# A change to a kernel

A Trainium2 kernel in Tile for eight cores. Each change is traced through the code before it is run; then its result is given, and at the end why.

## The inputs

From the reference program:

~~~python
kernel_name = 'mk_conv_preact_d2_conv_nchw256_746050'
~~~

The reference program's inputs, by name, type and shape, before any split over the cores:

~~~text
x: bfloat16 [8, 256, 128, 128]
L0_conv_Wp: bfloat16 [512, 256]
L0_conv_bp: bfloat16 [512]
L0_conv_Wm: bfloat16 [256, 256]
L0_conv_bm: bfloat16 [256]
L0_conv_alpha: bfloat16 [1]
L0_conv_beta: bfloat16 [1]
L1_conv_w1: bfloat16 [16, 256]
L1_conv_w2: bfloat16 [256, 16]
~~~

## The kernel

This version passes the check below.

~~~python
import numpy as np
from concourse import mybir
import concourse.bass as bass
from concourse.libnrt import get_dma_mask_from_physical, PhysicalAddress, logical_to_physical_core_id
BF = mybir.dt.bfloat16
F32 = mybir.dt.float32
ACTF = mybir.ActivationFunctionType
ALU = mybir.AluOpType
AX = mybir.AxisListType
NARM = 128
def input_shard_spec():
    return {"x": (None, None, ("core_a", "core_b"), "hbm")}
def _phys(arm, rank):
    tgt = arm.logical - arm.logical % 8 + rank
    return logical_to_physical_core_id(tgt, 0 if NARM == 128 else arm.logical // 128, trn_type="TRN2")
def _route(arm, rank):
    dst = logical_to_physical_core_id(arm.logical - arm.logical % 8 + rank, 0, trn_type="TRN2")
    pa = PhysicalAddress.from_phys(dst, node_id=arm.node_id_4)
    return pa, get_dma_mask_from_physical(arm.pa.phys, dst)
def _send(cc, arm, targets, src, sem):
    dsts = []
    for rank, ap in targets:
        pa, mask = _route(arm, rank)
        dsts.append(bass.Dst(ap, rid=pa.rid, pnc=pa.pnc, write_sem=sem.sem if hasattr(sem, "sem") else sem))
    cc.remote_dma_fused([bass.RemoteDMATransfer(dma_engine_mask=mask, src=src, dsts=dsts)])
def kernel(tc, ins, outs):
    from contextlib import ExitStack
    nc = tc.nc
    x, Wp, bp, Wm, bm = (ins[k] for k in ("x", "L0_conv_Wp", "L0_conv_bp", "L0_conv_Wm", "L0_conv_bm"))
    alpha, beta, w1, w2 = (ins[k] for k in ("L0_conv_alpha", "L0_conv_beta", "L1_conv_w1", "L1_conv_w2"))
    out = outs[0]
    NI = 8
    V, A, P, G = nc.vector, nc.scalar, nc.tensor, nc.gpsimd
    groups = [list(range(8))]
    pid = nc.sync.partition_id()
    is0 = nc.sync.snap(pid == 0)
    with ExitStack() as es:
        def pool(name, bufs):
            return es.enter_context(tc.sbuf_pool(name=name, bufs=bufs))
        def ppool(name, bufs):
            return es.enter_context(tc.psum_pool(name=name, bufs=bufs))
        const = pool("const", 1)
        xp = pool("xp", 5)
        ro_p = pool("ro", 2)
        yp_p = pool("yp", 2)
        sq_p = pool("sq", 2)
        bt_p = pool("bt", 7)
        oh_p = pool("oh", 5)
        land_p = pool("land", 3)
        w = pool("w", 2)
        u = pool("u", 1)
        sm = pool("sm", 2)
        ps_sim = ppool("ps_sim", 2)
        ps_bt = ppool("ps_bt", 2)
        ps_mm = ppool("ps_mm", 2)
        ps_ag = ppool("ps_ag", 1)
        ps_s = ppool("ps_s", 1)
        nc.scalar.preload_act_table_set("natural_log_exp_and_others")
        eyeb_np = np.eye(128, dtype=np.float32)
        grp_np = np.kron(np.eye(16), np.ones((8, 8))).astype(np.float32)
        b32_np = np.kron(np.eye(4), np.ones((32, 32))).astype(np.float32)
        cmask_np = np.zeros((128, 2, 2), np.float32)
        for pch in range(128):
            cmask_np[pch, (pch // 32) // 2, (pch // 32) % 2] = 1
        par_np = np.zeros((128, 4), np.float32)
        par_np[0::2, 0] = 1
        par_np[1::2, 1] = 1
        par_np[:, 2:4] = -par_np[:, 0:2]
        ex_np = np.zeros((128, 128), np.float32)
        ex_np[0:16] = grp_np[0:128:8]
        cst = np.concatenate([eyeb_np, grp_np, b32_np, cmask_np.reshape(128, 4), par_np, ex_np], axis=1)
        cst_sb = const.tile([128, 520], F32, name="cst_sb")
        nc.sync.dma_start(out=cst_sb[:], in_=nc.inline_tensor(cst, name="cst_all")[:, :])
        idf = cst_sb[:, 0:128]
        grp = cst_sb[:, 128:256]
        cmask = cst_sb[:, 384:388].rearrange("p (a b) -> p a b", a=2)
        exp16 = cst_sb[0:16, 392:520]
        par = cst_sb[:, 388:392]
        idb = const.tile([128, 128], BF, name="idb")
        V.tensor_copy(out=idb[:], in_=idf)
        b32 = const.tile([128, 128], BF, name="b32")
        V.tensor_copy(out=b32[:], in_=cst_sb[:, 256:384])
        dm = const.tile([128, 2], F32, name="dm")
        dg_np = np.zeros((8, 2), np.float32)
        for r in range(8):
            if r % 2 == r // 4:
                dg_np[r, (r // 2) % 2] = 1
        dgt = nc.inline_tensor(dg_np, name="dgt")
        nc.sync.dma_start(out=dm[:], in_=dgt[bass.ds(pid, 1), :].to_broadcast([128, 2]))
        pv_ = nc.vector.partition_id()
        hb = nc.vector.snap(pv_ % 2)
        hg = nc.gpsimd.snap(nc.gpsimd.partition_id() % 2)
        stg = land_p.tile([128, 7, 1024], BF, name="land")
        wst = stg[:, 0, 0:1024].rearrange("p (g c) -> p g c", g=4)
        nc.scalar.dma_start(out=wst, in_=Wp.rearrange("(g p) c -> p g c", p=128))
        wmst = stg[:, 1, 0:512].rearrange("p (g c) -> p g c", g=2)
        nc.scalar.dma_start(out=wmst, in_=Wm.rearrange("(g p) c -> p g c", p=128))
        w1st = stg[0:16, 2, 0:256]
        nc.scalar.dma_start(out=w1st, in_=w1[:, :])
        w2st = stg[:, 3, 0:32].rearrange("p (g c) -> p g c", g=2)
        nc.scalar.dma_start(out=w2st, in_=w2.rearrange("(g p) c -> p g c", p=128))
        bst = const.tile([128, 2], BF, name="bst")
        nc.scalar.dma_start(out=bst[:], in_=bm.rearrange("(g p) -> p g", p=128))
        bpp_st = const.tile([128, 2], BF, name="bpp_st")
        for fc in range(8):
            nc.scalar.dma_start(out=bpp_st[32 * (fc % 4):32 * (fc % 4) + 32, fc // 4:fc // 4 + 1],
                                in_=bp[64 * fc:64 * fc + 32].rearrange("(p o) -> p o", o=1))
        bpv_st = stg[:, 4, 0:512]
        nc.scalar.dma_start(out=bpv_st, in_=bp.rearrange("(o d) -> o d", o=1).to_broadcast([128, 512]))
        ab_st = const.tile([128, 2], BF, name="ab_st")
        nc.scalar.dma_start(out=ab_st[:, 0:1], in_=alpha.rearrange("(o f) -> o f", o=1).to_broadcast([128, 1]))
        nc.scalar.dma_start(out=ab_st[:, 1:2], in_=beta.rearrange("(o f) -> o f", o=1).to_broadcast([128, 1]))
        bmc = const.tile([128, 2], F32, name="bmc")
        V.tensor_copy(out=bmc[:], in_=bst[:])
        bpp = const.tile([128, 2], F32, name="bpp")
        V.tensor_copy(out=bpp[:], in_=bpp_st[:])
        bpv = const.tile([128, 4, 32], F32, name="bpv")
        bpv5 = bpv_st.rearrange("p (g f t j) -> p g f t j", g=4, f=2, t=2)
        V.tensor_scalar(out=bpv[:], in0=bpv5[:, :, 0, 1, :], scalar1=par[:, 0:1], scalar2=None, op0=ALU.mult)
        V.scalar_tensor_tensor(out=bpv[:], in0=bpv5[:, :, 1, 1, :], scalar=par[:, 1:2], in1=bpv[:], op0=ALU.mult, op1=ALU.add)
        abf = const.tile([128, 2], F32, name="abf")
        V.tensor_copy(out=abf[:], in_=ab_st[:])
        WpT = const.tile([128, 2, 2, 8, 32], BF, name="WpT")
        for g in range(4):
            pt = ps_bt.tile([128, 4, 128], BF, name="bt_ps")
            for a in range(2):
                P.transpose(pt[:, a, :], wst[:, g, 128 * a:128 * a + 128], idb[:])
            for a in range(2):
                for t in range(2):
                    V.tensor_copy(out=WpT[:, a, t, 2 * g:2 * g + 2, :],
                                  in_=pt[:, a, :].rearrange("p (f t j) -> p t f j", f=2, t=2)[:, t])
        WmT = const.tile([128, 2, 256], BF, name="WmT")
        for a in range(2):
            pt = ps_bt.tile([128, 4, 128], BF, name="bt_ps")
            for g in range(2):
                P.transpose(pt[:, g, :], wmst[:, g, 128 * a:128 * a + 128], idb[:])
            V.tensor_copy(out=WmT[:, a, :], in_=pt[:, 0:2, :].rearrange("p g d -> p (g d)"))
        w1T = const.tile([128, 2, 16], F32, name="w1T")
        w2T = const.tile([16, 2, 128], F32, name="w2T")
        pt = ps_bt.tile([128, 4, 128], BF, name="bt_ps")
        for a in range(2):
            P.transpose(pt[:, a, 0:16], w1st[:, 128 * a:128 * a + 128], idb[0:16, 0:16])
            P.transpose(pt[0:16, 2 + a, :], w2st[:, a, :], idb[:])
        V.tensor_copy(out=w1T[:], in_=pt[:, 0:2, 0:16])
        V.tensor_copy(out=w2T[:], in_=pt[0:16, 2:4, :])
        YV, CVS = [], []
        for i in range(5):
            t_ = const.tile([128, 2, 8, 33], BF, name=f"yv{i}")
            G.memset(t_[:, :, :, 32:33], 1.0)
            YV.append(t_)
        for i in range(2):
            t_ = const.tile([128, 4, 33], F32, name=f"cvs{i}")
            G.memset(t_[:, :, 32:33], 1.0)
            CVS.append(t_)
        Tbds = []
        for i in range(2):
            tb = const.tile([128, 4, 2, 32], BF, name=f"tbd{i}")
            G.memset(tb[:], 0.0)
            Tbds.append(tb)
        lnk = const.tile([128, 1], F32, name="lnk")
        V.memset(lnk[:], 10 * float(np.log(2.0)))
        S = {}
        NPIX = 1.0 / (8 * 128 * 128)
        def group_stats(mean, src4, r_):
            V.tensor_scalar(out=mean, in0=src4[:, 0:2], scalar1=NPIX, scalar2=None, op0=ALU.mult)
            t2 = sm.tile([128, 2], F32, name="gs_t2")
            V.scalar_tensor_tensor(out=t2[:], in0=mean, scalar=-1.0, in1=mean, op0=ALU.mult, op1=ALU.mult)
            V.scalar_tensor_tensor(out=t2[:], in0=src4[:, 2:4], scalar=NPIX, in1=t2[:], op0=ALU.mult, op1=ALU.add)
            V.tensor_scalar(out=t2[:], in0=t2[:], scalar1=0.0, scalar2=1e-5, op0=ALU.max, op1=ALU.add)
            A.activation(t2[:], t2[:], ACTF.Ln)
            A.activation(r_, t2[:], ACTF.Exp, scale=-0.5)
        ev = {}
        def at(slot, phase, fn, *args):
            ev.setdefault((slot, phase), []).append((fn, args))
        def load(n):
            d = S[n] = {}
            xt = d["xt"] = xp.tile([128, 2, 2, 1024], BF, name="xt")
            for a in range(2):
                nc.sync.dma_start(out=xt[:, :, a, :], in_=x[n, 128 * a:128 * a + 128].rearrange("p (k h) w -> p k (h w)", k=2))
        def px(n, a, b, ln=512):
            o = b * ln
            return S[n]["xt"][:, o // 1024, a, o % 1024:o % 1024 + ln]
        def p_pool(n, a):
            d = S[n]
            xt = d["xt"]
            if a == 0:
                d["own"] = w.tile([128, 64], F32, name="own")
                d["st1"] = sm.tile([128, 4], F32, name="st1")
            t1 = d["t1", a] = sq_p.tile([128, 4, 256], F32, name="v1a", tag="sq")
            for k in range(2):
                xa = xt[:, k, a, :].rearrange("p (h f) -> p h f", h=2)
                G.tensor_tensor(out=t1[:, 2 * k:2 * k + 2], in0=xa[:, :, 0:256], in1=xa[:, :, 256:512], op=ALU.add)
            G.tensor_tensor(out=t1[:, :, 0:128], in0=t1[:, :, 0:128], in1=t1[:, :, 128:256], op=ALU.add)
            G.tensor_tensor(out=t1[:, :, 0:64], in0=t1[:, :, 0:64], in1=t1[:, :, 64:128], op=ALU.add)
            A.activation(junk[:].rearrange("p (k f) -> p k f", k=2), xt[:, :, a, :], ACTF.Square, accum_out=d["st1"][:, 2 + a:3 + a])
        def p_red(n, a):
            d = S[n]
            V.tensor_reduce(out=d["own"][:, 32 * a:32 * a + 32].rearrange("p (g b) -> p g b", g=4),
                            in_=d.pop(("t1", a))[:, :, 0:64].rearrange("p g (b e) -> p g b e", e=8), axis=AX.X, op=ALU.add)
        def p_stat(n):
            d = S[n]
            own, st = d["own"], d["st1"]
            V.tensor_reduce(out=st[:, 0:2], in_=own[:].rearrange("p (a b) -> p a b", a=2), axis=AX.X, op=ALU.add)
            pss = ps_s.tile([128, 512], F32, name="small")
            P.matmul(pss[0:4, 0:16], lhsT=st[:], rhs=grp[:, 0:128:8], start=True, stop=True)
            pay = d["pay1"] = sm.tile([4, 16], F32, name="pay1")
            V.tensor_copy(out=pay[:], in_=pss[0:4, 0:16])
        def r1(n):
            d = S[n]
            pss = ps_s.tile([128, 512], F32, name="small")
            for R in range(8):
                P.matmul(pss[0:16, 0:4], lhsT=d["every"][:, R, :], rhs=idf[0:4, 0:4], start=(R == 0), stop=(R == 7))
            s4g = d["s4g"] = sm.tile([16, 4], F32, name="s4g")
            V.tensor_copy(out=s4g[:], in_=pss[0:16, 0:4])
            pb = d["pb"] = u.tile([128, 2, 64], BF, name="pb")
            V.tensor_scalar(out=pb[:].rearrange("p a (m s) -> p a m s", m=2), in0=d["pl"][:].rearrange("p m (a s) -> p a m s", a=2), scalar1=1.0 / 64, scalar2=None, op0=ALU.mult)
        def r2(n):
            d = S[n]
            pss = ps_s.tile([128, 512], F32, name="small")
            P.matmul(pss[:, 0:4], lhsT=exp16, rhs=d["s4g"][:], start=True, stop=True)
            s4 = sm.tile([128, 4], F32, name="s4")
            V.tensor_copy(out=s4[:], in_=pss[:, 0:4])
            mean = sm.tile([128, 2], F32, name="mean1")
            rr = d["rr"] = sm.tile([128, 2], F32, name="rr1")
            group_stats(mean[:], s4[:], rr[:])
            mm = d["mm"] = sm.tile([128, 2, 2], BF, name="mm")
            V.tensor_copy(out=mm[:, 0, :], in_=mean[:])
            V.tensor_tensor(out=mm[:, 1, :], in0=mean[:], in1=mm[:, 0, :], op=ALU.subtract)
        def r3(n):
            d = S[n]
            Ws = d["Ws"] = w.tile([128, 2, 512], BF, name="Ws")
            for a in range(2):
                V.tensor_scalar(out=Ws[:, a, :], in0=WpT[:, a].rearrange("p t f j -> p (t f j)"), scalar1=d["rr"][:, a:a + 1], scalar2=None, op0=ALU.mult)
        def r4(n):
            d = S[n]
            Ws, mm, pb = d["Ws"], d["mm"], d["pb"]
            psb = ps_s.tile([128, 512], F32, name="small")
            for g in range(2):
                for a in range(2):
                    P.matmul(psb[:, 2 * g:2 * g + 2], lhsT=Ws[:, a, 128 * g:128 * g + 128], rhs=mm[:, :, a], start=(a == 0 and g == 0), stop=(a == 1), skip_group_check=True)
            for h in range(2):
                for a in range(2):
                    P.matmul(psb[:, 256:512], lhsT=mm[:, h, a:a + 1].to_broadcast([128, 128]), rhs=Ws[:, a, 256:512], start=False, stop=(h == 1 and a == 1), skip_group_check=True)
            bpc = d["bpc"] = sm.tile([128, 2], F32, name="bpc")
            pb2 = psb[:, 0:4].rearrange("p (g h) -> p g h", g=2)
            V.tensor_tensor(out=bpc[:], in0=bpp[:], in1=pb2[:, :, 0], op=ALU.subtract)
            V.tensor_tensor(out=bpc[:], in0=bpc[:], in1=pb2[:, :, 1], op=ALU.subtract)
            bsel = d["bsel"] = w.tile([128, 4, 32], F32, name="bsel")
            pv = psb[:, 256:512].rearrange("p (g f j) -> p g f j", g=4, f=2)
            V.scalar_tensor_tensor(out=bsel[:], in0=pv[:, :, 0, :], scalar=par[:, 2:3], in1=bpv[:], op0=ALU.mult, op1=ALU.add)
            V.scalar_tensor_tensor(out=bsel[:], in0=pv[:, :, 1, :], scalar=par[:, 3:4], in1=bsel[:], op0=ALU.mult, op1=ALU.add)
        def r5(n):
            d = S[n]
            Ws, bpc, pb = d["Ws"], d["bpc"], d["pb"]
            psc = ps_s.tile([128, 512], F32, name="small")
            for g in range(2):
                for a in range(2):
                    P.matmul(psc[:, 64 * g:64 * g + 64], lhsT=Ws[:, a, 128 * g:128 * g + 128], rhs=pb[:, a],
                             start=(a == 0 and g == 0), stop=(a == 1), skip_group_check=True)
            cp = d["cp"] = u.tile([128, 128], F32, name="cp")
            csq = d["csq"] = u.tile([128, 128], BF, name="csq")
            for g in range(2):
                A.activation(cp[:, 64 * g:64 * g + 64], psc[:, 64 * g:64 * g + 64], ACTF.Identity, bias=bpc[:, g:g + 1])
                A.activation(csq[:, 64 * g:64 * g + 64], psc[:, 64 * g:64 * g + 64], ACTF.Square, bias=bpc[:, g:g + 1])
            pbd = d["pbd"] = u.tile([128, 2, 64, 2], BF, name="pbd")
            V.tensor_copy(out=pbd[:], in_=pb[:].rearrange("p a (s o) -> p a s o", o=1).to_broadcast([128, 2, 64, 2]))
        def r6(n):
            d = S[n]
            psn = ps_s.tile([128, 512], F32, name="small")
            P.matmul(psn[:, 0:128], lhsT=b32[:], rhs=d["csq"][:], start=True, stop=True)
            cn = d["cn"] = u.tile([128, 128], F32, name="cn")
            V.tensor_scalar(out=cn[:], in0=psn[:, 0:128], scalar1=1e-24, scalar2=float(2.0 ** 20), op0=ALU.max, op1=ALU.mult)
            A.activation(cn[:], cn[:], ACTF.Ln)
            A.activation(cn[:], cn[:], ACTF.Exp, scale=-0.5, bias=lnk[:])
        def r7(n):
            d = S[n]
            cn, cp = d["cn"], d["cp"]
            V.scalar_tensor_tensor(out=cn[:], in0=cn[:], scalar=abf[:, 0:1], in1=cp[:], op0=ALU.mult, op1=ALU.mult)
            cbd = d["cbd"] = w.tile([128, 2, 2, 64, 2], BF, name="cbd")
            for m in range(2):
                for fp in range(2):
                    A.activation(cbd[:, :, m, :, fp], cn[:].rearrange("p (g s) -> p g s", g=2), ACTF.Copy, scale=cmask[:, m, fp:fp + 1])
        def r8(n):
            d = S[n]
            pbd, Ws = d["pbd"], d["Ws"]
            psv = ps_s.tile([128, 512], F32, name="small")
            for a in range(2):
                P.matmul(psv[:, 0:256], lhsT=pbd[:, a].rearrange("p s o -> p (s o)"), rhs=Ws[:, a, 256:512], start=(a == 0), stop=(a == 1))
            cvs = d["cvs"] = CVS[n % 2]
            pv4 = psv[:, 0:256].rearrange("p (g f j) -> p g f j", g=4, f=2)
            A.activation(cvs[:, :, 0:32], pv4[:, :, 0, :], ACTF.Copy, scale=par[:, 0:1])
            V.scalar_tensor_tensor(out=cvs[:, :, 0:32], in0=pv4[:, :, 1, :], scalar=par[:, 1:2], in1=cvs[:, :, 0:32], op0=ALU.mult, op1=ALU.add)
        def yconv(n, b, g):
            d = S[n]
            if b % 2 == 0 and g == 0:
                d["yp", b // 2] = yp_p.tile([128, 2, 1024], BF, name="yp")
            if g == 0:
                d["ysq", b] = sq_p.tile([128, 2, 512], BF, name="ysq")
            yp, ysq = d["yp", b // 2], d["ysq", b]
            pm = ps_mm.tile([128, 512], F32, name="mm")
            for a in range(2):
                P.matmul(pm[:], lhsT=d["Ws"][:, a, 128 * g:128 * g + 128], rhs=px(n, a, b), start=(a == 0), stop=(a == 1))
            sl = slice(512 * (b % 2), 512 * (b % 2) + 512)
            A.activation(yp[:, g, sl], pm[:], ACTF.Identity, bias=d["bpc"][:, g:g + 1])
            if g == 0:
                V.tensor_tensor(out=ysq[:, g, :], in0=yp[:, g, sl], in1=yp[:, g, sl], op=ALU.mult)
            else:
                A.activation(ysq[:, g, :], pm[:], ACTF.Square, bias=d["bpc"][:, g:g + 1])
        def norm(n, b):
            d = S[n]
            ysq = d.pop(("ysq", b))
            psq = ps_s.tile([128, 512], F32, name="small")
            for q in range(4):
                for g in range(2):
                    P.matmul(psq[:, 8 * q + 4 * g:8 * q + 4 * g + 4], lhsT=ysq[:, g, 128 * q:128 * q + 128], rhs=b32[:, 0:128:32], start=(q == 0 and g == 0), stop=True, skip_group_check=True)
            inv = d["inv", b] = sm.tile([128, 32], F32, name="inv")
            V.tensor_scalar(out=inv[:], in0=psq[:, 0:32], scalar1=1e-24, scalar2=float(2.0 ** 20), op0=ALU.max, op1=ALU.mult)
            A.activation(inv[:], inv[:], ACTF.Ln)
            A.activation(inv[:], inv[:], ACTF.Exp, scale=-0.5, bias=lnk[:])
        def sim(n, t):
            d = S[n]
            q = t % 8
            pq = d["sim", t] = ps_sim.tile([128, 512], F32, name="sim")
            for g in range(2):
                P.matmul(pq[:, 256 * g:256 * g + 256], lhsT=d["yp", t // 8][:, g, 128 * q:128 * q + 128], rhs=d["cbd"][:, g].rearrange("p a s b -> p (a s b)"),
                         start=(g == 0), stop=True, skip_group_check=True)
        def maxeq(n, t):
            d = S[n]
            pq = d.pop(("sim", t))
            if t % 4 == 0:
                d["mx", t // 4] = sm.tile([128, 32], F32, name="mx")
            if t % 2 == 0:
                d["oh", t // 2] = oh_p.tile([128, 2, 512], BF, name="oh")
            mx, oh = d["mx", t // 4], d["oh", t // 2]
            j = 8 * (t % 4)
            V.tensor_reduce(out=mx[:, j:j + 8].rearrange("p (g f) -> p g f", f=2), in_=pq[:].rearrange("p (g s f) -> p g f s", g=4, f=2), axis=AX.X, op=ALU.max)
            mxb = mx[:, j:j + 8].rearrange("p (g o f) -> p g o f", g=4, o=1).to_broadcast([128, 4, 64, 2])
            V.tensor_tensor(out=oh[:, t % 2].rearrange("p (g s f) -> p g s f", g=4, f=2), in0=pq[:].rearrange("p (g s f) -> p g s f", g=4, f=2), in1=mxb, op=ALU.is_equal)
        def yval(n, pr):
            d = S[n]
            yv = d["yv", pr] = YV[(8 * n + pr) % 5]
            pm = ps_mm.tile([128, 512], F32, name="mm")
            for qq in range(2):
                for a in range(2):
                    P.matmul(pm[:, 256 * qq:256 * qq + 256], lhsT=px(n, a, 2 * pr + qq, 128), rhs=d["Ws"][:, a, 256:512],
                             start=(qq == 0 and a == 0), stop=(a == 1), skip_group_check=True)
            A.copy(out=yv[:, :, :, 0:32].rearrange("p t f j -> p (t f) j"), in_=pm[:].rearrange("p (f j) -> p f j", j=32))
        def z1(n, b):
            d = S[n]
            z = d["z", b] = sm.tile([128, 32], F32, name="z")
            V.tensor_tensor(out=z[:], in0=d.pop(("mx", b))[:], in1=d.pop(("inv", b))[:], op=ALU.mult)
            V.tensor_scalar(out=z[:], in0=z[:], scalar1=abf[:, 1:2], scalar2=-80.0, op0=ALU.add, op1=ALU.max)
            A.activation(z[:], z[:], ACTF.Exp, scale=-1.0)
        def z2(n, b):
            d = S[n]
            z = d.pop(("z", b))
            mv = d["mv", b] = sm.tile([128, 32], BF, name="mv")
            V.tensor_scalar(out=z[:], in0=z[:], scalar1=1.0, scalar2=None, op0=ALU.add)
            with nc.allow_low_precision("bf16 weights"):
                V.reciprocal(out=mv[:], in_=z[:])
        def mul(n, pr):
            d = S[n]
            mv = d["mv", pr // 2]
            t2 = pr % 2
            E_ = V
            mvb = mv[:, 16 * t2:16 * t2 + 16].rearrange("p (g o f) -> p g o f", g=8, o=1).to_broadcast([128, 8, 64, 2])
            ov = d["oh", pr][:].rearrange("p t (g s f) -> p (t g) s f", g=4, f=2)
            E_.tensor_tensor(out=ov, in0=ov, in1=mvb, op=ALU.mult)
        def scat(n, t):
            d = S[n]
            pr = t // 2
            if t == 0:
                d["pag"] = ps_ag.tile([128, 4, 66], F32, name="pag")
            if t % 2 == 0:
                d["pbt"] = ps_bt.tile([128, 8, 128], BF, name="bt_ps")
            if t % 4 == 0:
                d["BT", t // 4] = bt_p.tile([128, 4, 512], BF, name="BT")
            pag, pbt, oh, yv = d["pag"], d["pbt"], d["oh", pr], d["yv", pr]
            for g in range(4):
                lw = oh[:, t % 2, 128 * g:128 * g + 128]
                P.matmul(pag[:, g, :], lhsT=lw, rhs=yv[:, t % 2, 2 * g:2 * g + 2, :].rearrange("p f j -> p (f j)"),
                         start=(t == 0 and g == 0), stop=(t == 15), skip_group_check=True)
                P.transpose(pbt[:, 2 * g + t % 2, :], lw, idb[:])
            if t % 2 == 1:
                d.pop(("oh", pr)), d.pop(("yv", pr))
                BT = d["BT", t // 4]
                A.copy(out=BT[:, :, 256 * (pr % 2):256 * (pr % 2) + 256], in_=pbt[:].rearrange("p (g t) l -> p g (t l)", g=4))
            if t == 15:
                part = d["part"] = u.tile([128, 4, 33], F32, name="part")
                V.tensor_scalar(out=part[:], in0=pag[:, :, 0:33], scalar1=par[:, 0:1], scalar2=None, op0=ALU.mult)
                V.scalar_tensor_tensor(out=part[:], in0=pag[:, :, 33:66], scalar=par[:, 1:2], in1=part[:], op0=ALU.mult, op1=ALU.add)
        def d1(n):
            d = S[n]
            part, l2, cvs = d["part"], d["l2"], d["cvs"]
            tot = d["tot"] = u.tile([128, 4, 33], F32, name="tot")
            V.tensor_tensor(out=tot[:], in0=part[:], in1=cvs[:], op=ALU.add)
            V.tensor_tensor(out=tot[:], in0=tot[:], in1=l2[:], op=ALU.add)
            rc = sm.tile([128, 4], F32, name="rc")
            V.reciprocal(out=rc[:], in_=tot[:, :, 32])
            V.tensor_tensor(out=tot[:, :, 0:32], in0=tot[:, :, 0:32], in1=rc[:].rearrange("p (g o) -> p g o", o=1).to_broadcast([128, 4, 32]), op=ALU.mult)
            V.tensor_tensor(out=tot[:, :, 0:32], in0=tot[:, :, 0:32], in1=d["bsel"][:], op=ALU.add)
            tb = Tbds[n % 2]
            for f in range(2):
                A.activation(tb[:, :, f, :], tot[:, :, 0:32], ACTF.Copy, scale=par[:, f:f + 1])
        def d3(n):
            d = S[n]
            tb = Tbds[n % 2]
            ptt = ps_bt.tile([128, 8, 128], BF, name="bt_ps")
            for i in range(2):
                P.transpose(ptt[:, i, :], tb[:, 2 * i:2 * i + 2].rearrange("p g f j -> p (g f j)"), idb[:])
            Tt = d["Tt"] = u.tile([128, 2, 128], BF, name="Tt")
            V.tensor_copy(out=Tt[:], in_=ptt[:, 0:2, :])
        def d4(n):
            d = S[n]
            Tt = d["Tt"]
            Gs = d["Gs"] = u.tile([128, 4, 256], BF, name="Gs", tag="gs")
            for gg in range(2):
                sl = slice(64 * gg, 64 * gg + 64)
                pg = ps_mm.tile([128, 512], F32, name="mm")
                for g2 in range(2):
                    P.matmul(pg[:, 256 * g2:256 * g2 + 256], lhsT=Tt[sl, g2, :], rhs=WmT[sl, g2, :], start=(g2 == 0), stop=True, skip_group_check=True)
                A.copy(out=Gs[:, gg::2, :], in_=pg[:].rearrange("p (g d) -> p g d", g=2))
        def dconv(n, c):
            d = S[n]
            Gs = d["Gs"]
            b, a = c // 2, c % 2
            if c == 0:
                d["sa"] = sm.tile([128, 2, 4], F32, name="sa")
                d["st2"] = sm.tile([128, 6], F32, name="st2")
                d["trc"] = sm.tile([128, 2, 2], F32, name="trc")
                d["sq2"] = sm.tile([128, 2, 4], F32, name="sq2")
            xv = px(n, a, b)
            BT = d["BT", b]
            pm = ps_mm.tile([128, 512], F32, name="mm")
            act = True
            for g in range(4):
                P.matmul(pm[:], lhsT=Gs[:, g, 128 * a:128 * a + 128], rhs=BT[:, g, :], start=(g == 0), stop=(g == 3 and not act))
            acc = d["sa"][:, a, b:b + 1]
            if act:
                P.matmul(pm[:], lhsT=idb[:], rhs=xv, start=False, stop=True)
                A.activation(xv, pm[:], ACTF.Identity, bias=bmc[:, a:a + 1], accum_out=acc)
                if n == NI - 1:
                    V.scalar_tensor_tensor(out=junk[:, 512 * b:512 * b + 512], in0=xv, scalar=1.0, in1=xv, op0=ALU.mult, op1=ALU.mult, accum_out=d["sq2"][:, a, b:b + 1])
                    if b == 3:
                        diag(n, a)
            else:
                V.scalar_tensor_tensor(out=xv, in0=pm[:], scalar=bmc[:, a:a + 1], in1=xv, op0=ALU.add, op1=ALU.add, accum_out=acc)
        def d5(n, a):
            d = S[n]
            A.activation(junk[:].rearrange("p (k f) -> p k f", k=2), d["xt"][:, :, a, :], ACTF.Square, accum_out=d["st2"][:, 2 + a:3 + a])
            diag(n, a)
        def diag(n, a):
            d = S[n]
            xt, trc = d["xt"], d["trc"]
            base = xt[:, 0, a, :]
            tmp = sm.tile([128, 2, 2], F32, name="dtmp")
            for k in range(2):
                cand = bass.AP(tensor=base.tensor, offset=base.offset + 2048 * k + 16 * k, ap=[base.ap[0], [32, 2], [65, 16]])
                V.tensor_reduce(out=tmp[:, k, :], in_=cand, axis=AX.X, op=ALU.add)
            V.tensor_tensor(out=trc[:, a, :], in0=tmp[:, 0, :], in1=tmp[:, 1, :], op=ALU.add)
        def d6(n):
            d = S[n]
            st, trc = d["st2"], d["trc"]
            V.tensor_reduce(out=st[:, 0:2], in_=d["sa"][:], axis=AX.X, op=ALU.add)
            if n == NI - 1:
                V.tensor_reduce(out=st[:, 2:4], in_=d["sq2"][:], axis=AX.X, op=ALU.add)
            V.tensor_tensor(out=trc[:], in0=trc[:], in1=dm[:].rearrange("p (o k) -> p o k", o=1).to_broadcast([128, 2, 2]), op=ALU.mult)
            V.tensor_reduce(out=st[:, 4:6], in_=trc[:], axis=AX.X, op=ALU.add)
            pss = ps_s.tile([128, 512], F32, name="small")
            P.matmul(pss[0:6, 0:128], lhsT=st[:], rhs=idf, start=True, stop=True)
            pay = d["pay2"] = u.tile([6, 128], F32, name="pay2")
            V.tensor_copy(out=pay[:], in_=pss[0:6, 0:128])
        def f1(n):
            d = S[n]
            pss = ps_s.tile([128, 512], F32, name="small")
            for R in range(8):
                P.matmul(pss[:, 0:6], lhsT=d["every2"][:, R, :], rhs=idf[0:6, 0:6], start=(R == 0), stop=(R == 7))
            s6 = d["s6"] = sm.tile([128, 6], F32, name="s6")
            V.tensor_copy(out=s6[:], in_=pss[:, 0:6])
        def f2(n):
            d = S[n]
            s6 = d["s6"]
            psg = ps_s.tile([128, 512], F32, name="small")
            P.matmul(psg[:, 0:4], lhsT=grp, rhs=s6[:, 0:4], start=True, stop=True)
            mean = d["mean2"] = sm.tile([128, 2], F32, name="mean2")
            rr = d["rr2"] = sm.tile([128, 2], F32, name="rr2")
            group_stats(mean[:], psg, rr[:])
        def f3(n):
            d = S[n]
            s6, mean, rr = d["s6"], d["mean2"], d["rr2"]
            yc = sm.tile([128, 2], F32, name="yc")
            V.scalar_tensor_tensor(out=yc[:], in0=s6[:, 4:6], scalar=1.0 / 128, in1=mean[:], op0=ALU.mult, op1=ALU.subtract)
            V.tensor_tensor(out=yc[:], in0=yc[:], in1=rr[:], op=ALU.mult)
            psh = ps_s.tile([128, 512], F32, name="small")
            for a in range(2):
                P.matmul(psh[0:16, 0:1], lhsT=w1T[:, a, :], rhs=yc[:, a:a + 1], start=(a == 0), stop=(a == 1))
            h = d["h"] = sm.tile([16, 1], F32, name="h")
            V.tensor_scalar(out=h[:], in0=psh[0:16, 0:1], scalar1=0.0, scalar2=None, op0=ALU.max)
        def f4(n):
            d = S[n]
            psz = ps_s.tile([128, 512], F32, name="small")
            for a in range(2):
                P.matmul(psz[:, a:a + 1], lhsT=w2T[:, a, :], rhs=d["h"][:], start=(a == 0), stop=True, skip_group_check=True)
            sg = d["sg"] = sm.tile([128, 2], F32, name="sg")
            V.tensor_scalar(out=sg[:], in0=psz[:, 0:2], scalar1=-1.0, scalar2=80.0, op0=ALU.mult, op1=ALU.min)
            A.activation(sg[:], sg[:], ACTF.Exp)
        def f5(n):
            d = S[n]
            xt, sg, rr, mean = d["xt"], d["sg"], d["rr2"], d["mean2"]
            V.tensor_scalar(out=sg[:], in0=sg[:], scalar1=1.0, scalar2=None, op0=ALU.add)
            V.reciprocal(out=sg[:], in_=sg[:])
            V.tensor_tensor(out=sg[:], in0=sg[:], in1=rr[:], op=ALU.mult)
            Ac = sm.tile([128, 2], F32, name="Ac")
            V.tensor_scalar(out=Ac[:], in0=sg[:], scalar1=1.0, scalar2=None, op0=ALU.add)
            Bc = sm.tile([128, 2], F32, name="Bc")
            V.scalar_tensor_tensor(out=Bc[:], in0=sg[:], scalar=-1.0, in1=mean[:], op0=ALU.mult, op1=ALU.mult)
            sx = d["sx"] = u.tile([128, 2, 1024], BF, name="sx")
            ro = d["ro"] = ro_p.tile([128, 2, 16, 128], BF, name="ro")
            xm = xt[:].rearrange("p k a f -> p (k a f)")
            for a in range(2):
                V.tensor_scalar(out=sx[:, a, :], in0=xm[:, bass.ds(2048 * (1 - hb) + 1024 * a, 1024)], scalar1=Ac[:, a:a + 1], scalar2=Bc[:, a:a + 1], op0=ALU.mult, op1=ALU.add)
            for a in range(2):
                E_ = V if n == NI - 1 else G
                hq = hb if n == NI - 1 else hg
                E_.tensor_scalar(out=ro[:, a, :, bass.ds(64 * hq, 64)], in0=xm[:, bass.ds(2048 * hq + 1024 * a, 1024)].rearrange("p (r c) -> p r c", c=64), scalar1=Ac[:, a:a + 1], scalar2=Bc[:, a:a + 1], op0=ALU.mult, op1=ALU.add)
        def f6(n):
            d = S[n]
            E_, hq = (V, hb) if n == NI - 1 else (G, hg)
            E_.tensor_copy(out=d["ro"][:].rearrange("p a r c -> p (a r) c")[:, :, bass.ds(64 * (1 - hq), 64)], in_=d["rx"][:].rearrange("p a (r c) -> p (a r) c", c=64))
        blk = {}
        def enter(B):
            outs_, bid = [], 0
            its = sorted(comms[B])
            for kind, n, j in its:
                d = S[n]
                if kind == "E1":
                    d["every"] = u.tile([4, 8, 16], F32, name="every1")
                    d["pl"] = u.tile([128, 2, 64], F32, name="pl")
                    outs_ += [d["every"][:], d["pl"][:]]
                elif kind == "E2":
                    d["l2"] = u.tile([128, 4, 33], F32, name="l2")
                    outs_.append(d["l2"][:])
                elif kind == "E3":
                    d["every2"] = u.tile([6, 8, 128], F32, name="every2")
                    outs_.append(d["every2"][:])
                elif kind == "E5":
                    d["rx"] = u.tile([128, 2, 1024], BF, name="rx")
                    outs_.append(d["rx"][:])
                else:
                    d["land", j] = land_p.tile([128, 7, 1024], BF, name="land")
                    outs_.append(d["land", j][:])
            ns = len(its) + sum(k == "E1" for k, _, _ in its)
            cm = tc.collective(replica_groups=groups, shared_outs=outs_, sems=ns, stream="s%d" % (B // 4 % 2), alternate_barrier_sems=True)
            blk[B] = (cm, cm.__enter__(), its)
        def body(B):
            cm, cc, its = blk.pop(B)
            si = iter(cc.sems)
            sems = {it: [next(si) for _ in range(2 if it[0] == "E1" else 1)] for it in its}
            def bcast(it):
                kind, n, j = it
                if kind in ("E1", "E3"):
                    d = S[n]
                    ev_, pay = (d["every"], d["pay1"]) if kind == "E1" else (d["every2"], d["pay2"])
                    inc = cc.remote_dma_broadcast_einops(ev_[:], pay[:], remote_sem=sems[it][0], repeat="R p f -> S p R f")
                    cc.wait_inc(sems[it][0], inc, acquire=[ev_[:]])
            late = any(it[0] == "E2" for it in its)
            if not late:
                for it in its:
                    bcast(it)
            p2p = [it for it in its if it[0] != "E3"]
            if p2p:
                for arm in tc.SwitchCoreId([mybir.EngineType.Pool], n=NARM):
                    r = arm.logical % 8
                    sent = False
                    for it in p2p:
                        kind, n, j = it
                        d = S[n]
                        sem = sems[it][-1]
                        if kind == "E1":
                            m = (r // 2) % 2
                            G.tensor_copy(out=d["pl"][:, m, :], in_=d["own"][:])
                            _send(cc, arm, [(r ^ 2, d["pl"][:, m, :])], d["own"][:], sem)
                            sent = True
                        elif kind == "E2":
                            _send(cc, arm, [(r ^ 2, d["l2"][:])], d["part"][:], sem)
                            sent = True
                        elif kind == "E5":
                            _send(cc, arm, [(r ^ 1, d["rx"][:])], d["sx"][:], sem)
                            sent = True
                        elif r != 0:
                            src = d["ro"][:, j // 2].rearrange("p r c -> p (r c)")[:, 1024 * (j % 2):1024 * (j % 2) + 1024]
                            _send(cc, arm, [(0, d["land", j][:, r - 1, :])], src, sem)
                            sent = True
                    if not sent:
                        cc.wait_entry_barrier(synchronizes=[S[n]["land", j][:] for k, n, j in p2p])
                    if r == 0:
                        for it in p2p:
                            if it[0] == "E4":
                                cc.wait_inc(sems[it][0], 80, acquire=[S[it[1]]["land", it[2]][:]])
            for it in p2p:
                d = S[it[1]]
                if it[0] != "E4":
                    cc.wait_inc(sems[it][-1], 16, acquire=[d[{"E1": "pl", "E2": "l2", "E5": "rx"}[it[0]]][:]])
            if late:
                for it in its:
                    bcast(it)
            cm.__exit__(None, None, None)
        def store(n, j):
            d = S[n]
            a, h = j // 2, j % 2
            o = out[n, 128 * a:128 * a + 128].rearrange("p (r h f) w -> p r h (f w)", r=8, h=2)
            nc.sync.dma_start(out=o[:, 0, h, :], in_=d["ro"][:, a].rearrange("p r c -> p (r c)")[:, 1024 * h:1024 * h + 1024], cond=is0)
            for r in range(1, 8):
                nc.sync.dma_start(out=o[:, r, h, :], in_=d["land", j][:, r - 1, :], cond=is0)
            if j == 3:
                S.pop(n)
        junk = const.tile([128, 2048], BF, name="junk")
        comms = {}
        def comm(B, *it):
            comms.setdefault(B, []).append(it)
        for n in range(NI):
            T = 16 * n
            at(T - 30 if n >= 2 else -32 + n, 9, load, n)
            for a in range(2):
                at(T - 28 + 2 * a, 3, p_pool, n, a)
                at(T - 22 + a, 0, p_red, n, a)
            at(T - 20, 0, p_stat, n)
            comm(T - 18, "E1", n, 0)
            for s_, r_ in zip((-14, -12, -11, -9, -8, -7, -5, -4), (r1, r2, r3, r4, r5, r6, r7, r8)):
                at(T + s_, 7, r_, n)
            for c in range(8):
                at(T - 6 + 2 * c, 3, yconv, n, c // 2, c % 2)
            for b, s_ in enumerate((-1, 3, 7, 11)):
                at(T + s_, 4, norm, n, b)
            for t in range(16):
                at(T + t - 1, 1, sim, n, t)
                at(T + t, 2, maxeq, n, t)
                at(T + 5 + t, 6, scat, n, t)
            for pr in range(8):
                at(T + 2 * pr + 2, 5, yval, n, pr)
                at(T + 4 * (pr // 2) + 4 + pr % 2, 5, mul, n, pr)
            for b in range(4):
                at(T + 4 * b + 3, 5, z1, n, b)
                at(T + 4 * b + 4, 0, z2, n, b)
            comm(T + 22, "E2", n, 0)
            last = n == NI - 1
            at(T + 25, 0, d1, n)
            at(T + 26, 7, d3, n)
            at(T + 27, 7, d4, n)
            for c in range(8):
                at(T + 28 + c, 3, dconv, n, c)
            if not last:
                at(T + 35, 8, d5, n, 0)
                at(T + 36, 8, d5, n, 1)
            at(T + 37, 8, d6, n)
            oE = 38 if n >= NI - 2 else 42
            comm(T + oE, "E3", n, 0)
            at(T + oE + 4, 7, f1, n)
            at(T + oE + 5, 0, f2, n)
            at(T + oE + 5, 7, f3, n)
            at(T + oE + 6, 0, f4, n)
            at(T + oE + 6, 7, f5, n)
            comm(T + oE + 8, "E5", n, 0)
            at(T + oE + 11, 7, f6, n)
            for j in range(4):
                comm(T + oE + 12 + 4 * j, "E4", n, j)
                at(T + oE + 15 + 4 * j, 9, store, n, j)
        for B in comms:
            at(B - 2, 9, enter, B)
            at(B, 9, body, B)
        with tc.manual_schedule(engines={mybir.EngineType.Pool, mybir.EngineType.SP}):
            for key in sorted(ev):
                for fn, args in ev[key]:
                    fn(*args)
~~~

## The check

Each version is built for the chip and then run in the instruction-level simulator with its race detector on. The run must end, and the outputs must be finite and agree with the reference within bounds. A version can fail by a data race, a semaphore race, a deadlock, NaN or inf, wrong values, a read of memory that it has not written, or a refusal by the build. The simulator fills memory that was never written with NaN and refuses most reads of bytes that still belong to an earlier tile. Tile gives a tile its slot at its first write; tiles of one tag take their slots in the order in which the code first writes them, while other ready work may be reordered; a deadlock over slots is found when the kernel is built.

## Change 1, to the kernel above

~~~diff
--- before.py
+++ after.py
@@ -668,7 +668,7 @@
         for B in comms:
             at(B - 2, 9, enter, B)
             at(B, 9, body, B)
-        with tc.manual_schedule(engines={mybir.EngineType.Pool, mybir.EngineType.SP}):
+        with tc.manual_schedule():
             for key in sorted(ev):
                 for fn, args in ev[key]:
                     fn(*args)
~~~

### Trace

1. The single hunk replaces `tc.manual_schedule(engines={mybir.EngineType.Pool, mybir.EngineType.SP})` with `tc.manual_schedule()`. No tile, bank, semaphore, shape or index changes. What changes is the set of engines held to written order: Pool and SP were named, and now no engine is. The body of `manual_schedule` is not printed. The natural reading of an absent filter is every engine, so Vector, Scalar and Tensor also issue in the order of `sorted(ev)`.

2. Consequence to test. Data dependencies always point back in written order, so they cannot cycle in strict order. Slots can: if a tag's tile is first written before the last read of the tile `bufs` earlier in written order, and of every tile in between, the writer waits on later work. Before the change, Vector could run that later work first. Each tag therefore needs its live count in written order, with T = 16n.

3. Does `xp` (5) hold? `load(n+5)` is at T+50 phase 9; the last use is `f5` at T+48 phase 7. It holds: n=5 loads at 50, and `f5(0)` is at 48.

4. Do `yp` and `ysq` (2 each) hold? `yp` half 0 is written at T-6 and last read by `sim` t=7 at T+6; its slot is reused at T+10. `ysq` for b is written at T-6+4b and read by `norm` at T-1+4b; the tile two later starts at T+2+4b. Both hold.

5. Does `oh` (5) hold? Pair pr is written at T+2pr phase 2 and last read by `scat` at T+2pr+6 phase 6, so four are live. `BT` (7): the first write of block b is at T+6+4b and its last read is `dconv` at T+29+2b. Block 0's slot is wanted by the seventh tile after it, block 3 of n+1, at T+34, after T+29. Both hold.

6. PSUM: `sim` is written at T+t-1 phase 1 and read at T+t phase 2, two live in two slots. `pag` spans T+5 to T+20 and restarts at T+21. `pbt` is opened at an even t and copied at the next t; `d3` at T+26 phase 7 adds one short-lived tile. `small` and `mm` tiles are consumed inside one function. All fit.

7. Do the small statistics fit (`sm`, 2)? `inv` b+1 is written at T+3+4b phase 4, just before `z1(b)` at phase 5, so two are live. `bpc` is written at T-9, last read by `yconv` at T+8, and its slot is reused at T+23. `sa`, `st2` and `trc` run from T+28 to T+37 and repeat every 16. They fit.

8. Do the `w` tags (2) fit? `own` runs from T-28 to T-18. `Ws` is written by `r3` at T-11 and last read by `yval` pr=7 at T+16; n+2 writes at T+21. `cbd` runs from T-5 to T+14, with n+2 at T+27. These fit.

9. Does `bsel`, also in `w`, fit? `r4` is zipped with -9, so `d["bsel"] = w.tile(...)` is first written at T-9 phase 7. Its last read is in `d1`: `in1=d["bsel"][:]`, at T+25 phase 0. The write for n+2 is at T+32-9 = T+23 phase 7, before T+25. Three tiles are live in two slots.

10. Numbers: `bsel(0)` is written at slot -9, `bsel(1)` at 7 and `bsel(2)` at 23, while `d1(0)` reads `bsel(0)` at 25. The writer at 23 is `V.scalar_tensor_tensor(out=bsel[:], ...)` and the reader at 25 is `V.tensor_tensor(... in1=d["bsel"][:] ...)`, both on Vector. In written order Vector must finish `r4(2)` before `d1(0)`, and `r4(2)` needs the slot that only `d1(0)` frees. `bsel(1)` cannot help, since `d1(1)` is at 41.

11. Could the old version get past this? `d1(0)` needs `l2` from the E2 body at slot 22, `part` from slot 20 and `cvs` from -4, none depending on `r4(2)`, so a reorderable Vector runs it first. That freedom is what the hunk removes.

12. Forecast: with all engines in written order, Vector blocks on its own later instruction at the third `bsel`, on every schedule, and the slot cycle is found at build. No data race or wrong value comes earlier, since tile dependencies are unchanged. The remaining uncertainty is the unprinted default argument.

Verdict before the run: it deadlocks (chance of passing: 8 in 100).

### Result

The version deadlocked.

~~~text
concourse.bass_interp.DeadlockException: Deadlock detected!
Tile xt_3847 (needed by I-3848, InstDMACopy from kernel.py::179) is waiting for a slot of tag 'xt' (without tag= or offset=, a tile's tag is its name) of pool 'xp' (bufs=5); all of that tag's slots are held by xt_1764, xt_256, xt_259, xt_2764, xt_994.
Tile bsel_2085 (needed by I-2086, InstTensorScalarPtr from kernel.py::250) is waiting for a slot of tag 'bsel' (without tag= or offset=, a tile's tag is its name) of pool 'w' (bufs=2); all of that tag's slots are held by bsel_1161, bsel_607.
Tile small_2119 (needed by I-2120, InstMatmult from kernel.py::258) is waiting for a slot of tag 'small' (without tag= or offset=, a tile's tag is its name) of pool 'ps_s' (bufs=1); all of that tag's slots are held by small_2073.
If the tiles on a line above must be live at the same time, raise bufs= for their tag or give some of them another tag.
Core 0, ins I-2087, InstTensorScalarPtr from kernel.py::251 deadlocked waiting for instruction I-2086, InstTensorScalarPtr from kernel.py::250 to complete in instruction I-2087
Core 0, ins I-2089, InstTensorScalarPtr from kernel.py::358 deadlocked waiting for instruction I-2087, InstTensorScalarPtr from kernel.py::251 to start in instruction I-2089
Core 0, ins I-2090, InstReciprocal from kernel.py::360 deadlocked waiting for instruction I-2089, InstTensorScalarPtr from kernel.py::358 to complete in instruction I-2090
Core 0, ins I-2096, InstTensorReduce from kernel.py::336 deadlocked waiting for instruction I-2090, InstReciprocal from kernel.py::360 to start in instruction I-2096
Core 0, ins I-2097, InstTensorTensor from kernel.py::338 deadlocked waiting for instruction I-2096, InstTensorReduce from kernel.py::336 to complete in instruction I-2097
Core 0, ins I-2103, InstTensorTensor from kernel.py::368 deadlocked waiting for instruction I-2090, InstReciprocal from kernel.py::360 to complete in instruction I-2103
[cut]
~~~

## Trying a fix

Steps 9 and 10 found it: `bsel_2085` is the tile of `r4(2)`, and `bsel_607` and `bsel_1161` are those of n=0 and n=1. `small_2119` waits behind it on `small_2073`, and `xt_3847` is likely a consequence. The repair supplies a third `bsel` slot.

~~~diff
--- before.py
+++ after.py
@@ -49,4 +49,5 @@
         land_p = pool("land", 3)
         w = pool("w", 2)
+        bsel_p = pool("bsel", 3)
         u = pool("u", 1)
         sm = pool("sm", 2)
@@ -246,5 +247,5 @@
             V.tensor_tensor(out=bpc[:], in0=bpp[:], in1=pb2[:, :, 0], op=ALU.subtract)
             V.tensor_tensor(out=bpc[:], in0=bpc[:], in1=pb2[:, :, 1], op=ALU.subtract)
-            bsel = d["bsel"] = w.tile([128, 4, 32], F32, name="bsel")
+            bsel = d["bsel"] = bsel_p.tile([128, 4, 32], F32, name="bsel")
             pv = psb[:, 256:512].rearrange("p (g f j) -> p g f j", g=4, f=2)
             V.scalar_tensor_tensor(out=bsel[:], in0=pv[:, :, 0, :], scalar=par[:, 2:3], in1=bpv[:], op0=ALU.mult, op1=ALU.add)
~~~

With three slots, `bsel(0)` is wanted again by `r4(3)` at slot 39, after `d1(0)` at 25. Every other tag, counted in written order, frees its slot before reuse; `BT`, `pag` and `land` are tight but hold. The third slot adds 512 bytes per partition to roughly 209,200 in use, under about 212,800. The risks left are that space estimate and an ordering effect of the unprinted schedule code. Chance of passing: 91 in 100.

The patched version passed the check.

The run confirms that a third `bsel` slot ends the deadlock and that no other tag deadlocks in written order; the patched version was not run on a chip. The patch cures the fault and keeps `tc.manual_schedule()` whole. It gives up 512 bytes per partition; the pass shows that the space suffices, not the total of 209,200. Moving `d1` to T+23 phase 0, after the E2 body at T+22, would also do by the code (not run).

## Why change 1 failed

A tile takes its slot at its first write, and it can take a used slot only after the last use of the tile that held it. In straight code, enough slots for the tiles live at once in written order always avoid a slot cycle. With fewer, a cycle forms where the last use of the old tile must itself wait for the write of the new one, as it must here, where both are on Vector and Vector is held to written order. Before the change only Pool and SP were fixed, so Vector could run `d1(0)` ahead of `r4(2)`, and two slots passed.

On a chip. The build stops while the instructions are being ordered, so no program exists and nothing reaches a chip.

The trace in hindsight. The forecast of a deadlock was right, by the real cause. Steps 9 and 10 decided it.

Step 8 is false in "`own` runs from T-28 to T-18". `p_pool` only makes that tile; its first write is `p_red` at T-22, and a slot is taken at the first write. The conclusion for `own` stands. Step 7 errs in the same way where it runs `st2` and `trc` from T+28: `dconv` only makes them there, and their first writes are in `d5` at T+35 (for the last n, `trc` in `dconv` at T+34 and `st2` in `d6` at T+37); of the three only `sa` is written at T+28. They fit all the same.

Steps 1 and 12 rested on the unprinted default argument; the message settles that Vector was held to order, since the `z2` instruction I-2089, which uses nothing that `r4` writes, waits for I-2087 to start. The failing run did not test the trace's other counts. The patched version did: it passed with every other tag's `bufs` as it was, so the trace's conclusion that they fit holds.

To carry over. When a change fixes more engines to written order, compare, for each tag, the place in written order (slot, phase and line) of the first write of the tile `bufs` later with that of the last use of the earlier one. A last use that comes later on the same fixed engine is a cycle, unless a tile in between can free its slot first. On another engine it is a cycle, with the same exception, where that use waits, directly or not, for the write; otherwise the write at most waits.
